# A change to a kernel

A Trainium2 kernel in raw Bass. Each change is traced through the code before it is run; then its result is given, and at the end why.

## The inputs

From the reference program:

~~~python
kernel_name = 'mk_decoder_preln_d2_seqx_r2_93de48'
~~~

The reference program's inputs, by name, type and shape:

~~~text
x: float32 [2, 2048, 512]
ctx_1024: float32 [2, 77, 512]
mask_BxSxS2_ff1: float32 [2, 2048, 77]
L0_attn_Wq: float32 [512, 512]
L0_attn_bq: float32 [512]
L0_attn_Wk: float32 [512, 512]
L0_attn_bk: float32 [512]
L0_attn_Wv: float32 [512, 512]
L0_attn_bv: float32 [512]
L0_xattn_Wq: float32 [512, 512]
L0_xattn_bq: float32 [512]
L0_xattn_Wk: float32 [512, 512]
L0_xattn_bk: float32 [512]
L0_xattn_Wv: float32 [512, 512]
L0_xattn_bv: float32 [512]
L0_ffn_qweights: int32 [6, 512, 512]
L0_ffn_scales: float32 [6, 512, 32]
L0_ffn_biases: float32 [6, 512]
L0_ffn_lora_a: float32 [6, 32, 512]
L0_ffn_lora_b: float32 [6, 512, 32]
L0_ffn_ln_gamma: float32 [3, 512]
L0_ffn_ln_beta: float32 [3, 512]
L1_attn_Wq: float32 [512, 512]
L1_attn_bq: float32 [512]
L1_attn_Wk: float32 [512, 512]
L1_attn_bk: float32 [512]
L1_attn_Wv: float32 [512, 512]
L1_attn_bv: float32 [512]
L1_attn_k_kernel: float32 [512, 1024]
L1_attn_k_D: float32 [512]
L1_attn_ssm_kernel: float32 [512, 1024]
L1_attn_D: float32 [512]
L1_attn_Wo: float32 [512, 512]
L1_attn_bo: float32 [512]
L1_xattn_Wq: float32 [512, 512]
L1_xattn_Wk: float32 [512, 512]
L1_xattn_Wv: float32 [512, 512]
L1_xattn_Wo: float32 [512, 512]
L1_ffn_gate_kernel: float32 [512, 64]
L1_ffn_w0: float32 [64, 512, 1024]
L1_ffn_w1: float32 [64, 512, 1024]
L1_ffn_wo: float32 [64, 1024, 512]
~~~

## The kernel

This version passes the check below. Parts that the changes do not touch are left out, as marked.

~~~python
import numpy as np
import concourse.bass as bass
from concourse import mybir
from contextlib import ExitStack
F32 = mybir.dt.float32
I32 = mybir.dt.int32
U32 = mybir.dt.uint32
ALU = mybir.AluOpType
ACT = mybir.ActivationFunctionType
AX = mybir.AxisListType
P = 128
B, S, D = 2, 2048, 512
N = B * S
KD = D // P
TJ = 4
CH = TJ * P
NC = N // CH
CB = S // CH
SK = 77
# ... lines 20 to 23 left out
    def __init__(self, st, name, per, unit=1, lead=1):
        self.sem = st.sem(name)
# ... lines 26 to 45 left out
    def sem(self, name):
        self.sems.append(self.nc.alloc_semaphore(f"{self.name}_{name}"))
        return self.sems[-1]
    def plain(self, eng):
        eng.sem_inc(self.passed, 1)
# ... lines 51 to 81 left out
    for _ in range(n):
        pe.transpose(bank[:, 0:P], ident[:, :], ident[:, :])
class Front:
    def __init__(self, st, ps, bank, src, x=None, xn=None, xT=None, norm=True, x_in=None):
        self.st, self.src, self.norm = st, src, norm
        self.x = x if x is not None else [st.sb("x0", [P, TJ, D]), st.sb("x1", [P, TJ, D])]
        self.xn = xn if xn is not None else st.sb("xn", [P, 2, TJ, D])
        self.xT = xT if xT is not None else st.sb("xT", [P, 2, KD, CH])
        self.bank, self.ps = bank, ps
# ... lines 91 to 147 left out
    def turn(self, pe, c, p, ident, nb=2):
        for j in range(TJ):
            self.turn_tile(pe, c, p, j, ident, nb)
    def turn_tile(self, pe, c, p, j, ident, nb=2):
# ... lines 152 to 156 left out
        bank = self.ps[:, self.bank + j % nb, :]
# ... lines 158 to 169 left out
def stage_attention(nc, x_in, x_out, ident_d, tri_d, wqT, wkT, wv, bq, bk, bv):
    NJ = S // P
    with Stage(nc, "at") as st:
        ps = st.banks()
        ident = st.sb("ident", [P, P])
# ... lines 175 to 191 left out
        xn = high[:, 2048:].rearrange("p (b j d) -> p b j d", b=2, j=TJ)
# ... lines 193 to 225 left out
        base_done = st.sem("base_done")
# ... lines 227 to 243 left out
        WIDE = [(None, t) for t in range(NJ)] + [(g, it) for g in range(4) for it in range(4 * g, NJ)]
        NW = len(WIDE)
        after = lambda b, g, it: b * NW + WIDE.index((g, it)) + 1
# ... lines 247 to 254 left out
        part = lambda c, j: c * TJ + j + 1
# ... lines 256 to 356 left out
            def evict(b, n):
                g, it = WIDE[n]
                dve.wait_ge(wide_mm, b * NW + n + 1)
                bank = ps[:, 4 + n % 4, :]
                if g is None:
                    dve.tensor_tensor(v[:, it, :], bank, bvB[:, :], ALU.add).then_inc(wide_done, 1)
                    return
                if g == 0:
                    dve.wait_ge(base_done, b * CB + it // TJ + 1)
                else:
                    dve.wait_ge(wide_done, after(b, g - 1, it))
                dve.tensor_tensor(acc[:, it, :], acc[:, it, :], bank, ALU.add).then_inc(wide_done, 1)
# ... lines 369 to 555 left out
    st = Stage(nc, tag, side)
    st.y = st.sb("y", [P, 2, TJ, D]) if edge else None
    st.tail = st.sem("tail")
    st.ident = st.sb("ident", [P, P])
    st.ctxT = st.sb("ctxT", [P, KD, B * SK])
    st.wk = st.sb("wk", [P, KD, D])
    st.wv = st.sb("wv", [P, KD, D])
    st.wq = st.sb("wq", [P, KD, D])
    st.x = st.sb("x", [P, XR, TJ, D])
    st.bias = st.sb("bias", [P, 3, KD])
    st.bvB = st.sb("bvB", [SK, D])
    st.ident_in = st.sem("ident_in")
    st.c_ld = st.sem("c_ld")
    st.k_ld = [st.sem(f"k_ld{k}") for k in range(KD)]
    st.v_ld = st.sem("v_ld")
    st.b_ld = st.sem("b_ld")
    st.q_in = st.sem("q_in")
    st.x_ld = [st.sem(f"x_ld{r}") for r in range(XR)]
# ... lines 574 to 585 left out
    st.early = early
    return st
def stage_cross(nc, st, ahead, nxt, x_in, x_out, mask_d, biased=False, wo=None, xn_out=None):
    HB = H // 2
    U = 2 * TJ
    G = NC * U
# ... lines 592 to 597 left out
    ident, ctxT, wk_s, wv_s, wq_s, x, bias, bvB = st.ident, st.ctxT, st.wk, st.wv, st.wq, st.x, st.bias, st.bvB
    ident_in, c_ld, k_ld, v_ld, b_ld, q_in, x_ld = st.ident_in, st.c_ld, st.k_ld, st.v_ld, st.b_ld, st.q_in, st.x_ld
    with st:
        ps = st.banks()
# ... lines 602 to 608 left out
        xn = st.sb("xn", [P, 2, TJ, D])
# ... lines 610 to 661 left out
        o_done = st.sem("o_done")
        o_mm = st.sem("o_mm")
# ... lines 664 to 666 left out
        part = lambda c, t: c * TJ + t + 1
# ... lines 668 to 682 left out
        def freed(events, n):
            kind, i = events[n]
# ... lines 685 to 897 left out
        def _(act):
# ... lines 899 to 916 left out
            for m in range(KD):
                act.wait_ge(kv_mm, m + 1)
                for h in range(4):
                    q = slice(h * HD, (h + 1) * HD)
                    dst = kblk[q, :, m, h % 2 * SK:(h % 2 + 1) * SK]
# ... lines 922 to 961 left out
        def _(pe):
# ... lines 963 to 979 left out
            def score(g):
# ... lines 981 to 988 left out
                for mm in range(2):
                    m = 2 * half + mm
                    for o in range(2):
                        rows = slice(o * P // 2, (o + 1) * P // 2)
# ... lines 993 to 1063 left out
def open_ffn(nc, side, x_in, ident_d, qw, scT, la, lbT):
    R = la.shape[1]
    st = Stage(nc, "ff", side)
    st.R = R
    st.ident = st.sb("ident", [P, P])
    st.tail = st.sem("tail")
    st.x = st.sb("x", [P, 2, TJ, D])
    st.qi = st.sb("qi", [P, KD, D], I32)
    st.sc = st.sb("sc", [P, KD, D])
    st.la = st.sb("la", [KD * R, 2, P])
    st.lb = st.sb("lb", [KD * R, 2, D])
    st.ident_in = st.sem("ident_in")
    st.x_in = [st.sem("x_in0"), st.sem("x_in1")]
    st.q_in = st.sem("q_in")
    st.lora_in = st.sem("lora_in")
    def load_w(sp, b, i):
# ... lines 1080 to 1083 left out
        if i == 0:
            for k in range(KD):
                rows = slice(k * R, (k + 1) * R)
                sp.dma_start(st.la[rows], la[2 * b:2 * b + 2, :, k * P:(k + 1) * P].rearrange("i r d -> r i d")).then_inc(st.lora_in, 16)
                sp.dma_start(st.lb[rows], lbT[2 * b:2 * b + 2].rearrange("i r d -> r i d")).then_inc(st.lora_in, 16)
# ... lines 1089 to 1092 left out
    st.load_w, st.early = load_w, early
    return st
def stage_ffn(nc, st, nxt, x_in, x_out, bias, gamma, beta):
    NB = 3
    NS = NB * NC
    HK = KD // 2
    HW = D // 2
    ident, x, qi, sc, la_s, lb_s = st.ident, st.x, st.qi, st.sc, st.la, st.lb
    ident_in, x_in_s, q_in, lora_in = st.ident_in, st.x_in, st.q_in, st.lora_in
    with st:
        ps = st.banks()
        xn = st.sb("xn", [P, 2, TJ, D])
        hT = st.sb("hT", [P, KD, N])
        w = st.sb("w", [P, 2, 2, KD, D])
        w_t = st.sb("w_t", [P, 3, HK, HW])
        w_s = st.sb("w_s", [P, 3, HK, HW])
        b0 = st.sb("b0", [P, NB, D])
        b1c = st.sb("b1c", [P, NB, KD])
        gam = st.sb("gam", [P, NB, KD])
        bet = st.sb("bet", [P, NB, KD])
        y = st.sb("y", [P, TJ, D])
        h_s = st.sb("h_s", [P, 2, 4, HK, P])
# ... lines 1115 to 1123 left out
        gT = st.sb("gT", [P, KD, CH])
        g_t = st.sb("g_t", [P, 3, HK, HW])
# ... lines 1126 to 1130 left out
        w_done = st.sem("w_done")
        w_t_done = st.sem("w_t_done")
        w_s_done = st.sem("w_s_done")
        g_t_done = st.sem("g_t_done")
# ... lines 1135 to 1147 left out
        g_mm = st.sem("g_mm")
        g_done = st.sem("g_done")
# ... lines 1150 to 1161 stand in the diff
        LAST = (NB - 1) * NC
        units = [(FIRST, 0, tb) for tb in range(2)]
# ... lines 1164 to 1176 stand in the diff
            if b:
                s = b * NC - 7 + k if i == 0 else b * NC - 3 + 2 * (k // 2)
# ... lines 1179 to 1182 left out
        for s in range(-1, NS):
            for j in TILES:
                ticket(("x", 0, TILES.index(j)) if s < 0 else ("g", s, j))
# ... lines 1186 to 1194 left out
        def side_free(key):
# ... lines 1196 to 1199 left out
            return [{"x": lambda c, j: (hT_set, part(c, j)), "g": lambda s, j: (g_done, seq(s, j)), "l": lambda n: (w_done, n + 1)}[k[0]](*k[1:])]
        def rows(s, u=None):
            c = s % NC
# ... lines 1203 to 1210 stand in the diff
            def load_x(c):
                if c >= 2:
# ... lines 1213 to 1226 left out
            for b in range(NB):
                sp.dma_start(b0[:, b], row(bias[2 * b])).then_inc(rows_in, 16)
                for dst, v in ((b1c, bias[2 * b + 1]), (gam, gamma[b]), (bet, beta[b])):
                    sp.dma_start(dst[:, b], v.rearrange("(k p) -> p k", p=P), allow_slow_non_contiguous=True).then_inc(rows_in, 16)
# ... lines 1231 to 1240 left out
            sp.wait_ge(c21_done, nth(FIRST, NC - 1, 1))
            st.plain(sp)
            sp.dma_start(b0[:, 0], row(bias[2 * NB - 1])).then_inc(b1_in, 16)
# ... lines 1244 to 1246 left out
            for c in range(2):
                sp.dma_start(x[:, c], chunk_rows(x_in, c)).then_inc(x_in_s[c], 16)
# ... lines 1249 to 1261 stand in the diff
                    st.plain(sp)
                    nxt.early(sp)
                if c + 2 < NC:
                    sp.wait_ge(base_done, c + 1)
# ... lines 1266 to 1270 left out
        def _(pool):
# ... lines 1272 to 1295 left out
            def mix_rows(s, tb):
# ... lines 1297 to 1299 left out
                else:
                    for done in chunk_set(s - NC):
                        pool.wait_ge(*done)
                if s:
                    pool.wait_ge(p7_mm, nth(FIRST, s - 1, tb))
                a11, a12 = hT[:, 0:HK, rows(s, tb)], hT[:, HK:KD, rows(s, tb)]
                a21, a22 = hT[:, 0:HK, rows(s, tb + 2)], hT[:, HK:KD, rows(s, tb + 2)]
                pool.tensor_tensor(h_s[:, tb, S1], a21, a22, ALU.add).then_inc(h_s_done, 1)
                pool.wait_ge(h_s_done, n + 1)
                pool.tensor_tensor(h_s[:, tb, S2], h_s[:, tb, S1], a11, ALU.subtract).then_inc(h_s_done, 1)
                pool.wait_ge(h_s_done, n + 2)
                pool.tensor_tensor(h_s[:, tb, S4], a12, h_s[:, tb, S2], ALU.subtract).then_inc(h_s_done, 1)
                pool.wait_ge(h_s_done, n + 3)
                pool.tensor_tensor(h_s[:, tb, S3], a11, a21, ALU.subtract).then_inc(h_s_done, 1)
            def mix_hidden(s):
                n = 4 * s
                if s == 0:
# ... lines 1317 to 1324 stand in the diff
                pool.wait_ge(g_t_done, n + 2)
                pool.tensor_tensor(g_t[:, X2], g22, g12, ALU.subtract).then_inc(g_t_done, 1)
                pool.wait_ge(g_t_done, n + 3)
                pool.tensor_tensor(g_t[:, X4], g21, g_t[:, X2], ALU.subtract).then_inc(g_t_done, 1)
            def base(c):
# ... lines 1330 to 1335 left out
                pool.tensor_tensor(xn[:, c % 2], x[:, c % 2], b0[:, 0, :].unsqueeze(1).to_broadcast([P, TJ, D]), ALU.add).then_inc(base_done, 1)
            rstd(0)
            for tb in range(2):
# ... lines 1339 to 1345 stand in the diff
                if s >= 0 and s + 1 < NS:
                    rstd2(s + 1, 1)
                if s + 2 < NS:
# ... lines 1349 to 1354 left out
                c = s + 2 - LAST
# ... lines 1356 to 1358 left out
        def _(dve):
# ... lines 1360 to 1372 left out
            def dequantise(n):
# ... lines 1374 to 1376 left out
                dst = w[:, b % 2, i, k, :]
                if b == 2 and k == 0:
                    dve.wait_ge(p4_mm, nth(FIRST if i == 0 else SECOND, NC - 1, 1))
                dve.scalar_tensor_tensor(dst, qi[:, k, :], 7.5, sc[:, k, :], ALU.subtract, ALU.mult).then_inc(scaled, 1)
                dve.wait_ge(scaled, n + 1)
                dve.wait_ge(lora_mm, n + 1)
                dve.scalar_tensor_tensor(dst, dst, 1.0 / 7.5, ps[:, lora_bank(n), :], ALU.mult, ALU.add).then_inc(w_done, 1)
            def mix_first(b):
                v = w[:, b % 2, 0]
                b11, b12, b21, b22 = v[:, 0:HK, lo], v[:, 0:HK, hi], v[:, HK:KD, lo], v[:, HK:KD, hi]
                dve.wait_ge(w_done, KD * (2 * b + 1))
                if b:
                    dve.wait_ge(p4_mm, nth(FIRST, b * NC - 1, 1))
                dve.tensor_tensor(w_t[:, X3], b22, b12, ALU.subtract).then_inc(w_t_done, 1)
                dve.wait_ge(w_t_done, 4 * b + 1)
                dve.tensor_tensor(b12, b12, b11, ALU.subtract).then_inc(w_t_done, 1)
                dve.wait_ge(w_t_done, 4 * b + 2)
# ... lines 1394 to 1399 stand in the diff
                dve.wait_ge(w_done, KD * (2 * b + 2))
                if b:
                    dve.wait_ge(p4_mm, nth(SECOND, b * NC - 1, 1))
                dve.tensor_tensor(w_s[:, X3], a11, a21, ALU.subtract).then_inc(w_s_done, 1)
                dve.wait_ge(w_s_done, 4 * b + 1)
                dve.tensor_tensor(a21, a21, a22, ALU.add).then_inc(w_s_done, 1)
                dve.wait_ge(w_s_done, 4 * b + 2)
                dve.tensor_tensor(w_s[:, X2], a21, a11, ALU.subtract).then_inc(w_s_done, 1)
                dve.wait_ge(w_s_done, 4 * b + 3)
                dve.tensor_tensor(w_s[:, X4], a12, w_s[:, X2], ALU.subtract).then_inc(w_s_done, 1)
            def hidden_stats(s, j):
                n = nth(FIRST, s, j % 2)
                dve.wait_ge(c11_done if j < 2 else c21_done, n)
                dve.wait_ge(c12_done if j < 2 else c22_done, n)
# ... lines 1414 to 1421 left out
            def work(g, slot):
                kind, s, tb = units[g]
                if kind == FIRST:
                    c = s + 2
                    if s == 0 and slot == 0:
                        for n in at_step[-1][2 * tb:2 * tb + 2]:
                            dequantise(n)
                    if tb == 0 and s == 1 and slot == 0:
                        hidden_stats(0, 3)
                        hidden_moments(0, 1)
                    if tb == 0 and s == 1 and slot == 0:
                        row_stats(2, 2)
                        row_stats(2, 3)
                        row_moments(2)
                    if tb == 1 and s == 1 and slot == 0:
                        mix_second(0)
                    if tb == 0 and c < NC:
                        row_stats(c, slot // 2)
                    if tb == 1:
                        hidden_stats(s, slot)
                    if tb == 1 and slot == 2:
                        hidden_moments(s, 0)
                        if s == 0:
# ... lines 1445 to 1450 stand in the diff
                        if slot == 0:
                            hidden_stats(s + 1, 1)
                        if slot == 2:
                            hidden_stats(s + 1, 3)
                            hidden_moments(s + 1, 1)
                            if s in (NC - 2, 2 * NC - 2):
                                mix_first(s // NC + 1)
                    if tb == 1 and c < NC:
                        row_stats(c, 2 + slot // 2)
                    if tb == 1 and slot == 2:
                        if c < NC:
                            row_moments(c)
                        for n in at_step.get(s, ()):
                            dequantise(n)
            def places(g):
# ... lines 1466 to 1497 stand in the diff
                plus_bias(g, d22, e, 1, 1).then_inc(c22_set, 1)
                dve.wait_ge(p6_mm, n)
# ... lines 1500 to 1523 stand in the diff
            for n in range(KD // 2):
# ... lines 1525 to 1529 left out
                dequantise(n)
# ... lines 1531 to 1540 stand in the diff
                p = c % 2
                act.wait_ge(rs_done, 2 * c + 2)
                if c >= 2:
                    act.wait_ge(x_mm, part(c - 2, TJ - 1))
                for j in range(TJ):
                    act.activation(xn[:, p, j, :], x[:, p, j, :], ACT.Identity,
# ... lines 1547 to 1553 left out
            def keep(c, j):
                act.wait_ge(x_mm, part(c, j))
                act.activation(hT[:, :, rows(c, j)], ps[:, side_bank(("x", c, j)), :].rearrange("p (k t) -> p k t", k=KD), ACT.Copy).then_inc(hT_set, 1)
            def gelu(s, j):
# ... lines 1558 to 1567 stand in the diff
                i.then_inc(g_done, 1)
            normalise(0)
# ... lines 1570 to 1574 left out
            for s in range(-1, NS):
                for j in TILES:
# ... lines 1577 to 1580 left out
                for tb in range(2):
# ... lines 1582 to 1584 left out
                    if s + 1 < NS and (s >= 0 or tb == 1):
# ... lines 1586 to 1588 left out
        def _(pe):
# ... lines 1590 to 1593 left out
            def turn(c, j):
                pe.wait_ge(xn_done, part(c, j))
                bank = side(("x", c, j))
                for k in range(KD):
                    i = pe.transpose(bank[:, k * P:(k + 1) * P], xn[:, c % 2, j, k * P:(k + 1) * P], ident[:, :])
# ... lines 1599 to 1612 left out
            def product(bank, lhs, rhs, first):
                for k in range(HK):
                    i = pe.matmul(bank[:, 0:HW], lhs[:, k], rhs[:, k], start=first and k == 0, stop=k == HK - 1, skip_group_check=not first)
# ... lines 1616 to 1657 stand in the diff
                    if slot == 0 and s == 0:
                        for n in at_step[-1][2 * tb:2 * tb + 2]:
                            lora(n)
                    if tb == 0 and s:
                        for j in (TILES[0:2], TILES[2:3], TILES[3:4])[slot]:
                            turn_g(s - 1, j)
                    if slot == 2 and s == 0:
                        for j in (2 * tb, 2 * tb + 1):
                            turn(1, j)
                else:
                    if slot == 1 - tb and s + 2 < NC:
                        for j in (2 * tb, 2 * tb + 1):
                            turn(s + 2, j)
                    if slot == 1 and tb == 1:
                        for n in at_step.get(s, ()):
                            lora(n)
# ... lines 1674 to 1680 stand in the diff
                    if kind == FIRST:
                        if b == 0:
                            pe.wait_ge(hT_set, part(s, TJ - 1))
                        else:
                            for done in chunk_set(s - NC):
                                pe.wait_ge(*done)
                        if s % NC == 0:
                            pe.wait_ge(w_done, KD * (2 * b + 1))
                    else:
# ... lines 1690 to 1703 stand in the diff
                        pe.wait_ge(w_t_done, 4 * (b + 1))
                elif tb == 0:
                    pe.wait_ge(g_t_done, 4 * s + 2)
                    if s % NC == 0:
                        pe.wait_ge(w_s_done, 4 * (b + 1))
                product(eb, *op[5], True).then_inc(p5_mm, 1)
                side_work(g, 1)
                if kind == FIRST:
                    pe.wait_ge(h_s_done, 4 * (2 * s + tb) + 2)
                elif tb == 0:
                    pe.wait_ge(g_t_done, 4 * s + 3)
                pe.wait_ge(c11_set, n)
                product(ab, *op[6], False).then_inc(p6_mm, 1)
# ... lines 1717 to 1748 stand in the diff
            turn_idle(pe, ps[:, 6], ident, 12)
# ... lines 1750 to 1762 stand in the diff
    st.ident = st.sb("ident", [P, P])
    st.x0 = st.sb("x0", [P, TJ, D])
    st.ident_in = st.sem("ident_in")
    st.x_in = [st.sem("x_in0"), st.sem("x_in1")]
# ... lines 1767 to 1769 left out
    st.early = early
    return st
def stage_project(nc, st, nxt, x_in, outs, ws, biases):
# ... lines 1773 to 1776 left out
    HK = KD // 2
    UC = 4
    W = NC * UC
    ident, ident_in = st.ident, st.ident_in
    with st:
        ps = st.banks()
# ... lines 1783 to 1785 left out
        t_s = st.sb("t", [P, 4, HK, NH])
        s_s = st.sb("s", [P, 2, 4, HK, CH // 2])
# ... lines 1788 to 1794 left out
        p1_mm, p2_mm, p3_mm, p4_mm, p5_mm, p6_mm, p7_mm = (st.sem(f"p{i}_mm") for i in range(1, 8))
        c11_set, c12_set, c22_set = st.sem("c11_set"), st.sem("c12_set"), st.sem("c22_set")
        c11_done, c12_done, c21_done, c22_done = (st.sem(f"c{i}_done") for i in (11, 12, 21, 22))
# ... lines 1798 to 1855 left out
        def _(dve):
# ... lines 1857 to 1889 left out
            def c21(g):
                c, tb, n = unit(g)
                dve.wait_ge(p4_mm, g + 1)
                dve.tensor_tensor(y[:, c % 2, tb + 2, low(n)], ps[:, g % 2, 0:NPC], bias[:, low(n)], ALU.add).then_inc(c21_done, 1)
            def evict(g):
                c, tb, n = unit(g)
                p, q, slot = c % 2, g % 2, g % UC * 3
                a, b, e = ps[:, q, 0:NPC], ps[:, 2 + q, 0:NPC], ps[:, 4 + q, 0:NPC]
                y11, y12, y22 = y[:, p, tb, low(n)], y[:, p, tb, high(n)], y[:, p, tb + 2, high(n)]
                if g % UC == 0 and c >= 2:
                    dve.wait_ge(stored[p], 16 * 2 * M * (c // 2))
                dve.wait_ge(p1_mm, g + 1)
                dve.tensor_tensor(y11, a, bias[:, low(n)], ALU.add).then_inc(c11_set, 1)
                if g:
                    c21(g - 1)
                    ahead(c + 1, slot)
                else:
                    spare(T2)
                dve.wait_ge(p2_mm, g + 1)
                dve.wait_ge(c11_set, g + 1)
                dve.tensor_tensor(y11, b, y11, ALU.add).then_inc(c11_done, 1)
                if g:
                    ahead(c + 1, slot + 1)
                dve.wait_ge(p5_mm, g + 1)
                dve.tensor_tensor(y22, e, bias[:, high(n)], ALU.add).then_inc(c22_set, 1)
                if g == 0:
                    spare(T3)
                dve.wait_ge(p6_mm, g + 1)
                dve.tensor_tensor(y12, a, bias[:, high(n)], ALU.add).then_inc(c12_set, 1)
                if g == 0:
                    spare(T4)
                dve.wait_ge(p3_mm, g + 1)
                dve.wait_ge(c12_set, g + 1)
                dve.tensor_tensor(y12, e, y12, ALU.add).then_inc(c12_done, 1)
                dve.wait_ge(p7_mm, g + 1)
                dve.wait_ge(c22_set, g + 1)
                dve.tensor_tensor(y22, a, y22, ALU.add).then_inc(c22_done, 1)
                for i in range(0 if g == 0 else slot + 2, slot + 3):
                    ahead(c + 1, i)
# ... lines 1929 to 1932 left out
            b11, b12, b21, b22 = wl[:, 0:HK, :], wh[:, 0:HK, :], wl[:, HK:, :], wh[:, HK:, :]
# ... lines 1934 to 1948 left out
        def _(pe):
# ... lines 1950 to 1952 left out
            def product(bank, lhs, rhs, first):
                for k in range(HK):
                    i = pe.matmul(bank[:, 0:NPC], lhs[:, k], rhs[:, k], start=first and k == 0, stop=k == HK - 1, skip_group_check=not first)
                return i
            def rows(c, tb, right, lower):
                at = (tb + 2 * lower) * P
                return f.xT[:, c % 2, HK * right:HK * right + HK, at:at + P]
            def mixed(c, tb, s):
                return s_s[:, c % 2, s, :, tb * P:(tb + 1) * P]
            def p4(g):
                c, tb, n = unit(g)
                if g == 0:
                    pe.wait_ge(t_done, 4)
                pe.wait_ge(c22_done, g + 1)
                product(ps[:, g % 2], rows(c, tb, 1, 1), t_s[:, T4, :, low(n)], False).then_inc(p4_mm, 1)
# ... lines 1968 to 2010 left out
RES = 16
RT = 64
RORDER = list(range(0, RES, 2)) + list(range(1, RES, 2))
def transform_tables():
    j = np.arange(RES)
    t = np.arange(RT)
    lo = P // RES
# ... lines 2018 to 2041 left out
    st = Stage(nc, "cv", side)
    st.split = st.sb("split", [P, 2, P])
    st.fwd = st.sb("fwd", [P, RES, 2, RT])
    st.inv = st.sb("inv", [P, RES // 2, 2, P])
    st.join = st.sb("join", [P, 2, P])
    st.gain = st.sb("gain", [1, D // CW, 2, CW])
    st.xin = st.sb("xin", [P, 2, UN, CW])
    st.gain_in = st.sem("gain_in")
    st.tab_in = [st.sem(n) for n in ("split_in", "fwd_in", "inv_in", "join_in")]
    st.x_in = [st.sem("x_in0"), st.sem("x_in1")]
# ... lines 2052 to 2060 left out
    st.early = early
    return st
def stage_conv(nc, st, k_in, v_in, kv_d, y_out, kkT, ssT):
# ... lines 2064 to 2076 left out
    with st:
        ps = st.banks()
# ... lines 2079 to 2105 left out
        units = [("split", 0, u) for u in range(8)]
        slot_units = {}
        for n in range(NST + 1):
            for q in range(4):
                mine = []
                if q < 2 and n + 1 < NST:
                    mine = [("split", n + 1, 4 * q + u) for u in range(4)]
                if q >= 2 and n and is_seg[n - 1]:
                    mine = [("join", n - 1, 2 * (q - 2) + u) for u in range(2)]
                slot_units[n, q] = range(len(units), len(units) + len(mine))
                units += mine
        unit_at = {u: a for a, u in enumerate(units)}
# ... lines 2118 to 2146 left out
        def _(sp):
# ... lines 2148 to 2186 left out
            def store(n):
# ... lines 2188 to 2190 left out
                dst = kv_d if steps[n][1] == 0 else y_out
# ... lines 2192 to 2208 left out
            last = sum(is_seg)
# ... lines 2210 to 2212 left out
        def _(act):
            def take(a):
                kind, n, u = units[a]
# ... lines 2216 to 2219 left out
                if kind == "split":
                    if n and u % 4 == 0:
                        prior = n - 1
# ... lines 2223 to 2315 left out
        def _(pe):
            def aux(a):
                kind, n, u = units[a]
# ... lines 2319 to 2321 left out
                if kind == "split":
# ... lines 2323 to 2327 left out
                    rows = xin[:, n % 2, 2 * (u % 4):2 * (u % 4) + 2, :].rearrange("p i d -> p (i d)")
                    i = pe.matmul(bank, split[:, u // 4, :], rows, start=True, stop=True)
                else:
# ... lines 2331 to 2334 left out
                    for q in range(2):
                        rows = vt[:, e % 2, q, 2 * u:2 * u + 2, :].rearrange("p i d -> p (i d)")
# ... lines 2337 to 2351 left out
            def back(n, q):
# ... lines 2353 to 2356 left out
                for u in range(2):
                    for ri in range(2):
                        for o in range(2):
                            rows = slice(o * RT, (o + 1) * RT)
# ... lines 2361 to 2380 left out
        ps = st.banks()
        out = st.sb("out", [P, 2, TJ, D])
        ident = st.sb("ident", [P, P])
# ... lines 2384 to 2396 left out
        o_mm = st.count("o_mm", TJ)
        o_done = st.count("o_done", TJ)
# ... lines 2399 to 2409 left out
            def rows(c, p):
                sp.wait_ge(*xb_done(c - 2))
                st.plain(sp)
                sp.dma_start(xr[:, p], chunk_rows(x_in, c)).then_inc(x_ld[p], 16)
# ... lines 2414 to 2505 left out
NE, FF = 64, 1024
NTL = N // P
G = 64
# ... lines 2509 to 2511 left out
NSLOT = 2 * N // G + NE
# ... lines 2513 to 2524 left out
    st = Stage(nc, tag, side)
    st.tail = st.sem("tail")
    st.x0 = st.sb("x0", [P, TJ, D])
    st.ident = st.sb("ident", [P, P])
    st.gate = st.sb("gate", [P, KD, NE])
    st.before = st.sb("before", [P, P])
    st.iota = st.sb("iota", [P, NE])
    st.region = st.sb("region", [P, NE])
    st.step_buf = st.sb("step_buf", [P, NE])
    st.tiles = st.sb("tiles", [HALF, NG])
    st.token = st.sb("token", [P, NTL])
    st.pad = st.sb("pad", [P, SPAN * G * 2 // P])
    st.consts_in = st.sem("consts_in")
    st.x_in = [st.sem(f"x_in{r}") for r in range(RX)]
# ... lines 2539 to 2542 left out
        for dst, src in ((st.ident, ident_d), (st.before, before_d), (st.token, token_d), (st.tiles, tiles_d)):
            sp.dma_start(dst[:, :], src).then_inc(st.consts_in, 16)
        for dst, src in ((st.iota, iota_d), (st.region, region_d), (st.step_buf, buf_d), (st.pad, pad_d)):
            sp.dma_start(dst[:, :], src.to_broadcast([P, src.shape[1]])).then_inc(st.consts_in, 16)
    st.early = early
# ... lines 2548 to 2551 left out
    ident, gate_s, before, iota, region, step_buf, tiles, token, pad = st.ident, st.gate, st.before, st.iota, st.region, st.step_buf, st.tiles, st.token, st.pad
    consts_in, x_in = st.consts_in, st.x_in
    part = lambda c, t: c * TJ + t + 1
    with st:
        ps = st.banks()
# ... lines 2557 to 2561 left out
        work = st.sb("work", E3)
        oh = st.sb("oh", [P, 2, 2] + E3[1:])
        both = st.sb("both", [P, 2, TJ + 1, NE])
# ... lines 2565 to 2588 left out
        last = st.sb("last", [1, 1 + 2 * NE], I32)
# ... lines 2590 to 2830 left out
    st = Stage(nc, tag, side)
    st.ident = st.sb("ident", [P, P])
    st.part = st.sb("part", [P, 2])
    st.own = st.sb("own", [1, 3 * NSLOT + 1 + 2 * NE], I32)
    st.own_in = st.sem("own_in")
    st.raw = st.sb("raw", [P, 4, 2])
    st.raw_x = st.sb("raw_x", [P, 4, G // LANES, 2])
    st.raw_in = [st.sem(f"raw_in{p}") for p in range(4)]
    st.raw_x_in = [st.sem(f"raw_x_in{p}") for p in range(4)]
    st.shelf = [st.sb(f"shelf{n}", [P, NBUF, KD * FF]) for n in range(3)]
    st.consts_in = st.sem("consts_in")
    st.w_in = [st.sem(f"w{n}_in") for n in range(3)]
# ... lines 2843 to 2859 left out
    st.shelve, st.early, st.entry, st.fetch = shelve, early, entry, fetch
    return st
def stage_experts(nc, st, xn_d, table, out_d):
    XH = G // LANES
    HJ = FQ // P
    FC = FF // P
    NS = NSLOT
    ident, part, own, shelf, consts_in, w_in = st.ident, st.part, st.own, st.shelf, st.consts_in, st.w_in
    raw, raw_in, raw_x, raw_x_in, entry, own_in = st.raw, st.raw_in, st.raw_x, st.raw_x_in, st.entry, st.own_in
    with st:
        ps = st.banks()
# ... lines 2871 to 2873 left out
        w_s = [st.sb(f"w{n}", [P, KD * FF]) for n in range(3)]
# ... lines 2875 to 3119 left out
    def rows(name, n=N, w=D, dt=F32):
        return nc.dram_tensor(name, (n, w), dt).ap()
# ... lines 3122 to 3172 left out
~~~

## The check

Each version is built for the chip and then run in the instruction-level simulator with its race detector on. The run must end, and the outputs must be finite and agree with the reference within bounds. A version can fail by a data race, a semaphore race, a deadlock, NaN or inf, wrong values, a read of memory that it has not written, or a refusal by the build. The simulator fills memory that was never written with NaN and refuses most reads of bytes that still belong to an earlier tile. The race detector takes semaphore waits and drains, with what follows from them, as order. Queue order serves between TensorE's matmuls and transposes, except in the row-tile case below; on another engine it does not order a compute instruction's write after an earlier compute instruction's read, whatever the distance. It also counts as data races, when nothing orders them, two engines on one PSUM bank and 32-partition quadrant, reads included; two matmuls from different row tiles of one tiling mode into one bank and quadrant; and two Pool instructions in which different Q7 cores both read or both write the same 16 partitions, the cores being counted from each operand's start partition. A wait on an engine's compute instruction covers its earlier compute instructions. Most reads of SBUF or PSUM bytes last written under another tensor's name are refused, padding included.

## Change 1, to the kernel above

~~~diff
--- before.py
+++ after.py
@@ -1150,12 +1150,10 @@
         p1_mm, p2_mm, p3_mm, p4_mm, p5_mm, p6_mm, p7_mm = (st.sem(f"p{i}_mm") for i in range(1, 8))
         c11_set, c12_set, c22_set = st.sem("c11_set"), st.sem("c12_set"), st.sem("c22_set")
         c11_done, c12_done, c21_done, c22_done = (st.sem(f"c{i}_done") for i in (11, 12, 21, 22))
-        o_mm = st.sem("o_mm")
-        o_done = st.sem("o_done")
         base_done = st.sem("base_done")
         stored = [st.sem("stored0"), st.sem("stored1")]
         block = st.ctx.enter_context(nc.Block())
-        FIRST, SECOND, WHOLE = range(3)
+        FIRST, SECOND, THIRD = range(3)
         X2, X3, X4 = range(3)
         S1, S2, S4, S3 = range(4)
         TILES = (0, 2, 1, 3)
@@ -1164,13 +1162,12 @@
         for s in range(NS):
             if s + 1 < NS:
                 units += [(FIRST, s + 1, tb) for tb in range(2)]
-            units += [(SECOND if s < LAST else WHOLE, s, tb) for tb in range(2)]
+            units += [(SECOND if s < LAST else THIRD, s, tb) for tb in range(2)]
         unit_at = {u: g for g, u in enumerate(units)}
-        fast_before = [sum(k != WHOLE for k, _, _ in units[:g]) for g in range(len(units) + 1)]
-        nth = lambda kind, s, tb: fast_before[unit_at[kind, s, tb]] + 1
+        nth = lambda kind, s, tb: unit_at[kind, s, tb] + 1
+        second = lambda s: SECOND if s < LAST else THIRD
         part = lambda s, u: s * TJ + u + 1
         seq = lambda s, j: s * TJ + TILES.index(j) + 1
-        whole_part = lambda s, u: (s - LAST) * TJ + u + 1
         QUARTERS = [(b, i, k) for b in range(NB) for i in range(2) for k in range(KD)]
         at_step = {-1: list(range(KD, 2 * KD))}
         for n, (b, i, k) in enumerate(QUARTERS):
@@ -1203,8 +1200,8 @@
             return slice(c * CH, (c + 1) * CH) if u is None else slice(c * CH + u * P, c * CH + (u + 1) * P)
         lora_bank = lambda n: n if n < KD else side_bank(("l", n))
         lo, hi = slice(0, HW), slice(HW, D)
-        def chunk_set(s):
-            n = nth(SECOND, s, 1)
+        def chunk_set(s, tb=1):
+            n = nth(second(s), s, tb)
             return [(c11_done, n), (c12_done, n), (c22_done, n), (c21_done, n)]
         @block.sync
         def _(sp):
@@ -1249,13 +1246,15 @@
             for c in range(NC):
                 s = LAST + c
                 if c < NC - 1:
-                    sp.wait_ge(o_done, whole_part(s, TJ - 1))
-                    st.plain(sp)
+                    for done in chunk_set(s):
+                        sp.wait_ge(*done)
+                        st.plain(sp)
                     sp.dma_start(chunk_rows(x_out, c), xn[:, c % 2]).then_inc(stored[c % 2], 16)
                 else:
-                    for u in range(TJ):
-                        sp.wait_ge(o_done, whole_part(s, u))
-                        st.plain(sp)
+                    for u in TILES:
+                        for done in chunk_set(s, u % 2):
+                            sp.wait_ge(*done)
+                            st.plain(sp)
                         sp.dma_start(chunk_rows(x_out, c)[:, u, :], xn[:, c % 2, u, :]).then_inc(nxt.tail, 16)
                 if c == NC - 3:
                     sp.wait_ge(stored[0], 16)
@@ -1317,8 +1316,18 @@
                     pool.wait_ge(st.tail, 16 * TJ)
                 pool.wait_ge(g_done, part(s, TJ - 1))
                 if s:
-                    pool.wait_ge(p4_mm, nth(SECOND, s - 1, 1))
+                    pool.wait_ge(p4_mm, nth(second(s - 1), s - 1, 1))
                 g11, g12, g21, g22 = gT[:, 0:HK, lo], gT[:, 0:HK, hi], gT[:, HK:KD, lo], gT[:, HK:KD, hi]
+                if s >= LAST:
+                    g21, g12 = g12, g21
+                    pool.tensor_tensor(g_t[:, X3], g11, g21, ALU.subtract).then_inc(g_t_done, 1)
+                    pool.wait_ge(g_t_done, n + 1)
+                    pool.tensor_tensor(g21, g21, g22, ALU.add).then_inc(g_t_done, 1)
+                    pool.wait_ge(g_t_done, n + 2)
+                    pool.tensor_tensor(g_t[:, X2], g21, g11, ALU.subtract).then_inc(g_t_done, 1)
+                    pool.wait_ge(g_t_done, n + 3)
+                    pool.tensor_tensor(g_t[:, X4], g12, g_t[:, X2], ALU.subtract).then_inc(g_t_done, 1)
+                    return
                 pool.tensor_tensor(g_t[:, X3], g22, g12, ALU.subtract).then_inc(g_t_done, 1)
                 pool.wait_ge(g_t_done, n + 1)
                 pool.tensor_tensor(g12, g12, g11, ALU.subtract).then_inc(g_t_done, 1)
@@ -1339,7 +1348,7 @@
                 mix_rows(0, tb)
             rstd(1)
             for s in range(-1, NS):
-                if 0 <= s < LAST:
+                if s >= 0:
                     mix_hidden(s)
                 if s + 1 < NS:
                     rstd2(s + 1, 0)
@@ -1394,6 +1403,19 @@
                 dve.tensor_tensor(w_t[:, X2], b22, b12, ALU.subtract).then_inc(w_t_done, 1)
                 dve.wait_ge(w_t_done, 4 * b + 3)
                 dve.tensor_tensor(w_t[:, X4], b21, w_t[:, X2], ALU.subtract).then_inc(w_t_done, 1)
+            def mix_third():
+                b = NB - 1
+                v = w[:, b % 2, 1]
+                b11, b12, b21, b22 = v[:, 0:HK, lo], v[:, 0:HK, hi], v[:, HK:KD, lo], v[:, HK:KD, hi]
+                dve.wait_ge(w_done, KD * 2 * NB)
+                dve.wait_ge(p4_mm, nth(SECOND, LAST - 1, 1))
+                dve.tensor_tensor(w_s[:, X3], b22, b12, ALU.subtract).then_inc(w_s_done, 1)
+                dve.wait_ge(w_s_done, 4 * b + 1)
+                dve.tensor_tensor(b12, b12, b11, ALU.subtract).then_inc(w_s_done, 1)
+                dve.wait_ge(w_s_done, 4 * b + 2)
+                dve.tensor_tensor(w_s[:, X2], b22, b12, ALU.subtract).then_inc(w_s_done, 1)
+                dve.wait_ge(w_s_done, 4 * b + 3)
+                dve.tensor_tensor(w_s[:, X4], b21, w_s[:, X2], ALU.subtract).then_inc(w_s_done, 1)
             def mix_second(b):
                 v = w[:, b % 2, 1]
                 a11, a21, a12, a22 = v[:, 0:HK, lo], v[:, 0:HK, hi], v[:, HK:KD, lo], v[:, HK:KD, hi]
@@ -1445,6 +1467,8 @@
                             hidden_stats(0, 1)
                         if s - 1 == NC:
                             mix_second(1)
+                        if s - 1 == LAST:
+                            mix_third()
                 else:
                     c = s + 3
                     if tb == 0 and s + 1 < NS:
@@ -1466,32 +1490,44 @@
                 kind, s, tb = units[g]
                 if kind == FIRST:
                     return [y[:, tb + 2 * r, half_] for r in range(2) for half_ in (lo, hi)]
+                if kind == THIRD:
+                    return [xn[:, s % 2, tb + 2 * r, half_] for r in range(2) for half_ in (lo, hi)]
                 first = rows(s).start
                 return [hT[:, tb + 2 * r, first + h * HW:first + (h + 1) * HW] for r in range(2) for h in range(2)]
             def plus_bias(g, dst, bank, right, lower):
                 kind, s, tb = units[g]
                 if kind == FIRST:
                     return dve.tensor_tensor(dst, bank, b0[:, s // NC, hi if right else lo], ALU.add)
+                if kind == THIRD:
+                    return dve.tensor_tensor(dst, bank, dst, ALU.add)
                 u = tb + 2 * lower
                 return dve.scalar_tensor_tensor(dst, bank, b1c[:, s // NC, u:u + 1], dst, ALU.add, ALU.add)
             def c21(g):
-                dve.wait_ge(p4_mm, fast_before[g] + 1)
+                dve.wait_ge(p4_mm, g + 1)
+                if units[g][0] == THIRD:
+                    dve.wait_ge(c11_done, g + 1)
                 plus_bias(g, places(g)[2], ps[:, g % 2, 0:HW], 0, 1).then_inc(c21_done, 1)
             def evict(g):
                 kind, s, tb = units[g]
-                n = fast_before[g] + 1
+                n = g + 1
                 a, b, e = ps[:, g % 2, 0:HW], ps[:, 2 + g % 2, 0:HW], ps[:, 4 + g % 2, 0:HW]
                 d11, d12, d21, d22 = places(g)
                 dve.wait_ge(p1_mm, n)
                 if kind == FIRST and s:
                     dve.wait_ge(g_mm, seq(s - 1, tb))
+                if kind == THIRD and tb == 0:
+                    dve.wait_ge(base_done, s - LAST + 1)
                 plus_bias(g, d11, a, 0, 0).then_inc(c11_set, 1)
-                if g and units[g - 1][0] != WHOLE:
+                if g:
                     c21(g - 1)
                 work(g, 0)
                 dve.wait_ge(p2_mm, n)
                 dve.wait_ge(c11_set, n)
-                dve.tensor_tensor(d11, b, d11, ALU.add).then_inc(c11_done, 1)
+                if kind == THIRD:
+                    both = xn[:, s % 2, tb::2, lo]
+                    dve.tensor_tensor(both, ps[:, 2 + g % 2, :].rearrange("p (r d) -> p r d", r=2), both, ALU.add).then_inc(c11_done, 1)
+                else:
+                    dve.tensor_tensor(d11, b, d11, ALU.add).then_inc(c11_done, 1)
                 dve.wait_ge(p5_mm, n)
                 if kind == FIRST and s:
                     dve.wait_ge(g_mm, seq(s - 1, tb + 2))
@@ -1500,24 +1536,17 @@
                 plus_bias(g, d12, a, 1, 0).then_inc(c12_set, 1)
                 dve.wait_ge(p3_mm, n)
                 dve.wait_ge(c12_set, n)
-                dve.tensor_tensor(d12, e, d12, ALU.add).then_inc(c12_done, 1)
+                if kind == THIRD:
+                    dve.wait_ge(c22_set, n)
+                    both = xn[:, s % 2, tb::2, hi]
+                    dve.tensor_tensor(both, ps[:, 4 + g % 2, :].rearrange("p (r d) -> p r d", r=2), both, ALU.add).then_inc(c12_done, 1)
+                    dve.wait_ge(c12_done, n)
+                else:
+                    dve.tensor_tensor(d12, e, d12, ALU.add).then_inc(c12_done, 1)
                 dve.wait_ge(p7_mm, n)
                 dve.wait_ge(c22_set, n)
                 dve.tensor_tensor(d22, a, d22, ALU.add).then_inc(c22_done, 1)
                 work(g, 2)
-            def evict_whole(g):
-                _, s, tb = units[g]
-                c = s - LAST
-                for i in range(2):
-                    u = 2 * tb + i
-                    dve.wait_ge(o_mm, whole_part(s, u))
-                    if u == 0:
-                        dve.wait_ge(base_done, c + 1)
-                    o = xn[:, c % 2, u, :]
-                    dve.tensor_tensor(o, ps[:, 2 * i + g % 2, :], o, ALU.add).then_inc(o_done, 1)
-                    if i == 0 and units[g - 1][0] != WHOLE:
-                        c21(g - 1)
-                    work(g, 2 * i)
             for j in range(TJ):
                 row_stats(0, j)
             row_moments(0)
@@ -1531,10 +1560,8 @@
             mix_first(0)
             dve.wait_ge(rows_in, 16 * 12)
             for g in range(len(units)):
-                if units[g][0] == WHOLE:
-                    evict_whole(g)
-                else:
-                    evict(g)
+                evict(g)
+            c21(len(units) - 1)
         @block.scalar
         def _(act):
             def normalise(c):
@@ -1558,10 +1585,7 @@
                 b = s // NC
                 act.wait_ge(g_mm, seq(s, j))
                 if s and j == TILES[0]:
-                    if s - 1 < LAST:
-                        act.wait_ge(p4_mm, nth(SECOND, s - 1, 1))
-                    else:
-                        act.wait_ge(o_mm, whole_part(s - 1, TJ - 1))
+                    act.wait_ge(p4_mm, nth(second(s - 1), s - 1, 1))
                 for k in range(KD):
                     i = act.activation(gT[:, k, j * P:(j + 1) * P], ps[:, side_bank(("g", s, j)), k * P:(k + 1) * P], ACT.Gelu,
                                        bias=bet[:, b, k:k + 1], scale=gam[:, b, k:k + 1])
@@ -1616,42 +1640,32 @@
                 return i
             def operands(g):
                 kind, s, tb = units[g]
-                v = w[:, s // NC % 2, kind]
+                v = w[:, s // NC % 2, min(kind, SECOND)]
                 mine, next_ = slice(tb * P, (tb + 1) * P), slice(HW + tb * P, HW + (tb + 1) * P)
                 if kind == FIRST:
                     h = lambda k, u: hT[:, k:k + HK, rows(s, u)]
                     return {1: (h(0, tb), v[:, 0:HK, lo]), 2: (h(HK, tb), v[:, HK:KD, lo]), 4: (h(HK, tb + 2), w_t[:, X4]),
                             5: (h_s[:, tb, S1], v[:, 0:HK, hi]), 6: (h_s[:, tb, S2], w_t[:, X2]),
                             3: (h_s[:, tb, S4], v[:, HK:KD, hi]), 7: (h_s[:, tb, S3], w_t[:, X3])}
+                if kind == THIRD:
+                    return {1: (gT[:, 0:HK, mine], v[:, 0:HK, lo]), 2: (gT[:, HK:KD, mine], v[:, HK:KD, lo]), 4: (gT[:, HK:KD, next_], w_s[:, X4]),
+                            5: (gT[:, 0:HK, next_], v[:, 0:HK, hi]), 6: (g_t[:, X2, :, mine], w_s[:, X2]),
+                            3: (g_t[:, X4, :, mine], v[:, HK:KD, hi]), 7: (g_t[:, X3, :, mine], w_s[:, X3])}
                 return {1: (v[:, 0:HK, mine], gT[:, 0:HK, lo]), 2: (v[:, HK:KD, mine], gT[:, HK:KD, lo]), 4: (v[:, HK:KD, next_], g_t[:, X4]),
                         5: (v[:, 0:HK, next_], gT[:, 0:HK, hi]), 6: (w_s[:, X2, :, mine], g_t[:, X2]),
                         3: (w_s[:, X4, :, mine], gT[:, HK:KD, hi]), 7: (w_s[:, X3, :, mine], g_t[:, X3])}
             def p4(g):
                 kind, s, tb = units[g]
-                if kind == SECOND and tb == 0:
+                if kind != FIRST and tb == 0:
                     pe.wait_ge(g_t_done, 4 * s + 4)
-                pe.wait_ge(c22_done, fast_before[g] + 1)
+                pe.wait_ge(c22_done, g + 1)
                 product(ps[:, g % 2], *operands(g)[4], False).then_inc(p4_mm, 1)
-            def bank_a_free(g):
-                if g < 2:
-                    return
-                kind, s, tb = units[g - 2]
-                if kind == WHOLE:
-                    pe.wait_ge(o_done, whole_part(s, 2 * tb))
-                else:
-                    pe.wait_ge(c21_done, fast_before[g - 2] + 1)
-            def bank_b_free(g):
-                if g < 2:
-                    return
-                kind, s, tb = units[g - 2]
-                if kind == WHOLE:
-                    pe.wait_ge(o_done, whole_part(s, 2 * tb + 1))
-                else:
-                    pe.wait_ge(c11_done, fast_before[g - 2] + 1)
-            def bank_e_free(g):
-                prior = [h for h in range(g - 2, -1, -2) if units[h][0] != WHOLE]
-                if prior:
-                    pe.wait_ge(c12_done, fast_before[prior[0]] + 1)
+            def residual(g, k, bank):
+                _, s, tb = units[g]
+                for q in range(TJ):
+                    i = pe.matmul(bank[:, q * P:(q + 1) * P], hT[:, k + q % HK, rows(s, tb + q // HK * 2)], ident[:, :],
+                                  start=q >= HK, stop=True, skip_group_check=True)
+                return i
             def side_work(g, slot):
                 kind, s, tb = units[g]
                 if kind == FIRST:
@@ -1674,7 +1688,7 @@
             def fast(g):
                 kind, s, tb = units[g]
                 b = s // NC
-                n = fast_before[g] + 1
+                n = g + 1
                 ab, bb, eb = ps[:, g % 2], ps[:, 2 + g % 2], ps[:, 4 + g % 2]
                 op = operands(g)
                 if tb == 0:
@@ -1690,14 +1704,20 @@
                         pe.wait_ge(g_done, part(s, TJ - 1))
                         if s % NC == 0:
                             pe.wait_ge(w_done, KD * (2 * b + 2))
-                bank_a_free(g)
+                if g >= 2:
+                    pe.wait_ge(c21_done, g - 1)
                 product(ab, *op[1], True).then_inc(p1_mm, 1)
-                if g and units[g - 1][0] != WHOLE:
+                if g and units[g] != (THIRD, NS - 1, 0):
                     p4(g - 1)
                 side_work(g, 0)
-                bank_b_free(g)
-                product(bb, *op[2], True).then_inc(p2_mm, 1)
-                bank_e_free(g)
+                if g >= 2:
+                    pe.wait_ge(c11_done, g - 1)
+                last = product(bb, *op[2], True)
+                if kind == THIRD:
+                    last = residual(g, 0, bb)
+                last.then_inc(p2_mm, 1)
+                if g >= 2:
+                    pe.wait_ge(c12_done, g - 1)
                 if kind == FIRST:
                     pe.wait_ge(h_s_done, 4 * (2 * s + tb) + 1)
                     if s % NC == 0 and tb == 0:
@@ -1717,32 +1737,17 @@
                 side_work(g, 2)
                 if kind == FIRST:
                     pe.wait_ge(h_s_done, 4 * (2 * s + tb) + 3)
+                elif kind == THIRD and tb == 0:
+                    pe.wait_ge(g_t_done, 4 * s + 4)
                 pe.wait_ge(c22_set, n)
-                product(eb, *op[3], False).then_inc(p3_mm, 1)
+                last = product(eb, *op[3], False)
+                if kind == THIRD:
+                    last = residual(g, HK, eb)
+                last.then_inc(p3_mm, 1)
                 if kind == FIRST:
                     pe.wait_ge(h_s_done, 4 * (2 * s + tb) + 4)
                 pe.wait_ge(c12_set, n)
                 product(ab, *op[7], False).then_inc(p7_mm, 1)
-            def whole(g):
-                _, s, tb = units[g]
-                b = s // NC
-                if tb == 0:
-                    pe.wait_ge(g_done, part(s, TJ - 1))
-                    if s % NC == 0:
-                        pe.wait_ge(w_done, KD * (2 * b + 2))
-                for i in range(2):
-                    u = 2 * tb + i
-                    bank = ps[:, 2 * i + g % 2, :]
-                    (bank_b_free if i else bank_a_free)(g)
-                    for k in range(KD):
-                        pe.matmul(bank, gT[:, k, u * P:(u + 1) * P], w[:, b % 2, 1, k, :], start=k == 0, stop=False)
-                    for k in range(KD):
-                        o = pe.matmul(bank[:, k * P:(k + 1) * P], hT[:, k, rows(s, u)], ident[:, :], start=False, stop=k == KD - 1)
-                    o.then_inc(o_mm, 1)
-                    if i == 0:
-                        if units[g - 1][0] != WHOLE:
-                            p4(g - 1)
-                        side_work(g, 0)
             for n in range(KD):
                 lora(n)
             pe.wait_ge(ident_in, 16)
@@ -1750,13 +1755,12 @@
             for j in range(TJ):
                 turn(0, j)
             for g in range(len(units)):
-                if units[g][:2] == (WHOLE, NS - 1) and units[g][2] == 0:
+                if units[g] == (THIRD, NS - 1, 0):
+                    p4(g - 1)
                     for j in TILES:
                         turn_g(NS - 1, j)
-                if units[g][0] == WHOLE:
-                    whole(g)
-                else:
-                    fast(g)
+                fast(g)
+            p4(len(units) - 1)
 def open_project(nc, tag, side, x_in, ident_d, ws):
     st = Stage(nc, tag, side)
     st.tail = st.sem("tail")
~~~

### Trace

1. The diff, hunk by hunk.
 - Setup: `o_mm` and `o_done` go, `WHOLE` becomes `THIRD`, and `nth` becomes the unit index plus 1.
 - `chunk_set` takes `tb` and serves both kinds. SP now waits on it before each store.
 - `mix_hidden` gains a branch for `s >= LAST` on `gT` and `g_t`, and Pool calls it for every s.
 - `mix_third` writes `w_s` and part of `w`. `work` calls it at `s - 1 == LAST`.
 - `places`, `plus_bias`, `c21` and `evict` gain THIRD paths on `xn`. `evict_whole` goes and a final `c21` is added.
 - `gelu` waits on `p4_mm` for every s from 1 on.
 - PE gains THIRD operands, `residual`, a final `p4`, and an early `p4` before the last chunk. `whole` and the `bank_*_free` helpers go.

2. Counts. N = 4096, CH = 512, NC = 8, NB = 3, NS = 24, LAST = 16. There are 96 units, g = 0..95. The order starts F0, F0, F1, F1, S0, S0, and ends F23 (90, 91), T22 (92, 93), T23 (94, 95). Every unit now passes through `evict` and `fast`, so each of p1..p7 and each c-semaphore rises once per unit and g + 1 is the right count. `c21` and `p4` run one unit late, each closed by a call after its loop. The counts hold.

3. Is the algebra of the third product right? After `g21, g12 = g12, g21`, g21 is `gT[:, 0:HK, hi]` (second token half, A21) and g12 is A12.
 - Pool forms X3 = A11−A21, then g21 = A21+A22, X2 = g21−A11, X4 = A12−X2.
 - `mix_third` forms X3 = B22−B12, b12 = B12−B11, X2 = B22−b12, X4 = B21−X2.
 - The operands give p1 = A11B11, p2 = A12B21, p5 = (A21+A22)(B12−B11), p6 = X2·X2, p3 = X4·B22, p7 = X3·X3, p4 = A22·X4.
 - Bank a holds p1, then adds p6, p7 and p4. Outputs: c11 = p1+p2, c12 = p1+p6+p5+p3, c22 = p1+p6+p7+p5, c21 = p1+p6+p7+p4.
 These are the Winograd sums, with signs consistent.

4. Does `residual` destroy the product in its bank? In bank b, `product(bb, ..., True)` sets bits on columns 0..255. The matmuls for q = 0, 1 have `start=q >= HK` False and add hT chunks 0 and 1 for row tb. Those for q = 2, 3 start at columns 256 and 384. The Trainium skill's PSUM page says a first_mm clears the bits of the whole bank but no data, so columns 0..255 keep their sums, and nothing accumulates there afterwards. In bank e, p5 and then p3 accumulate before the residual, and the next write there is a fresh start. Column order is chunks k, k+1 of row tb, then of row tb+2, which fits `"p (r d) -> p r d"` against `xn[:, s % 2, tb::2, lo]` (rows tb and tb+2). In e, k = HK gives the hi half.

5. Is each residual added once, with DVE hazards ordered? On T16, tb 0: d11 = base + p1 after `base_done` 1. After `c11_set`, `both` adds p2 and the residual to d11, and the residual to d21. `c21` waits `c11_done` g+1 before adding bank a to d21. d22 takes p5 (`c22_set`) and d12 takes p1+p6 (`c12_set`). The hi `both` waits both semaphores, then `c12_done` is waited before d22 takes bank a. Every read-after-write on DVE has its semaphore, which the skill's VectorE page says the pipeline flush does not replace. Each instruction has one PSUM input and one SBUF input.

6. Could PE and DVE meet in a bank? For a: p6 waits `c11_set`, p7 waits `c12_set`, p4 waits `c22_done`, and the next use waits `c21_done` at g−1, meaning unit g−2. For b: `c11_done` g−1 covers the whole-bank read. For e: p3 and its residual wait `c22_set`, and the next p5 waits `c12_done` g−1. The full-bank reads wait `p2_mm` and `p3_mm`, which now sit on the last residual matmul. No overlap is left.

7. Are the mixes ordered against PE? `mix_third` runs in DVE's F17, tb 1, before T16. It waits `w_done` 24, and the last quarters are dequantised by S15. It waits `p4_mm` for S15, tb 1, which PE issues in F17, tb 0. Its `w_s_done` values run 9..12 and PE waits 12 before p5 of T16. Only b12 is changed in place; p1 and p2 read b11 and b21. On Pool, g21 is changed after X3 (wait n+1) and read by p5 after 4s+2. p6 waits 4s+3, and the new wait of 4s+4 precedes p3, which reads X4. gelu(s+1) overwrites `gT` after p4 of tb 1, which itself follows 4s+4, so Pool's reads are covered too.

8. Does Pool deadlock? At s = 16 it runs `mix_hidden(16)`, the row mixing, and later the printed `c = s + 2 - LAST` leads to base(2); the body of that wait is left out. A store of T16 needs c21 of T16, tb 1, done in evict of F18 after p1, which needs no base(2). p5 of F18 needs `mix_rows(18)`, whose call falls in the left-out lines under `if s + 2 < NS`, printed ahead of base. No cycle shows in the printed lines.

9. The end. Without an exception, gelu(23) would wait p4 of unit 93 while PE waited g_done(23). The line `p4(g - 1)` before `turn_g` issues it; its `c22_done` 94 comes from evict(93), which needs nothing later from PE. The `p4` in fast(94) is skipped, so none runs twice. fast(95) waits `c21_done` 94, met in evict(94). p4(95) then waits `c22_done` 96, and the last `c21` waits `p4_mm` 96.

10. Side work and stores. THIRD now runs slots 1 and 2 of `side_work`: `s + 2 < NC` is false, and `at_step` reaches 13 + 2 = 15 at most, so no extra lora is issued. SP waits all four done-counts, so `xn` is complete. In the last chunk, rows 0 and 2 wait unit 94, rows 1 and 3 unit 95. `hT` rows for the residual were waited through `chunk_set(s - NC)` in the matching FIRST unit. No new allocation appears.

11. The riskiest access is the residual matmul with start inside a bank that holds finished sums. It is closed by `start=q >= HK` with the clearing of bits only, and by `p2_mm` and `p3_mm` on the last matmul. No fault was found; the forecast is a pass, the left-out lines of Pool's loop and of `base` being the remaining uncertainty.

Verdict before the run: it passes the check (chance of passing: 87 in 100).

### Result

The version passed the check. It also gave the right result on a Trainium2 chip.

## Why change 1 passed

A near version failed with a data race:

~~~text
RaceCondition: Single-core race (core 0)
READ(ff_g_t) without proper synchronization with prior op WRITE(ff_g_t) which is Pool instruction #559, but this READ is only synchronized with Pool instructions through #558.
Prior Instruction I-8471 :  PL TensorTensor wait:S[ff_g_t_done]>=67 out=[dt.float32@ff_g_t_set+1024:[[1536, 128], [1, 512]]] in=[dt.float32@ff_gT_set+1024:[[2048, 128], [512, 2], [1, 256]], dt.float32@ff_g_t_set:[[1536, 128], [1, 512]]] op=AluOpType.subtract  update:S[ff_g_t_done]++1
[cut]
~~~

From that version to this one:

~~~diff
--- before.py
+++ after.py
@@ -1708,5 +1708,5 @@
                     pe.wait_ge(c21_done, g - 1)
                 product(ab, *op[1], True).then_inc(p1_mm, 1)
-                if g:
+                if g and units[g] != (THIRD, NS - 1, 0):
                     p4(g - 1)
                 side_work(g, 0)
@@ -1738,4 +1738,6 @@
                 if kind == FIRST:
                     pe.wait_ge(h_s_done, 4 * (2 * s + tb) + 3)
+                elif kind == THIRD and tb == 0:
+                    pe.wait_ge(g_t_done, 4 * s + 4)
                 pe.wait_ge(c22_set, n)
                 last = product(eb, *op[3], False)
@@ -1755,4 +1757,5 @@
             for g in range(len(units)):
                 if units[g] == (THIRD, NS - 1, 0):
+                    p4(g - 1)
                     for j in TILES:
                         turn_g(NS - 1, j)
~~~

The easiest place to break is the read of Pool's X4. In the SECOND product `g_t[:, X4]` is the operand of p4, and `p4` waits `g_t_done` for `4 * s + 4`. The THIRD product swaps the roles: p3 reads `g_t[:, X4, :, mine]`, and p3 of tb 0 is issued before the next unit reaches that wait in `p4`. The new `elif kind == THIRD and tb == 0: pe.wait_ge(g_t_done, 4 * s + 4)` closes it. For tb 1, the previous unit's `p4` has already waited before p3.

The near version lacks that line in the hunk at p3. Its message names a Pool subtract, I-8471, that waits `ff_g_t_done>=67`, and 67 is 4·16 + 3, so s = 16 = LAST. It writes `ff_g_t` at element 1024, which is slot X4 = 2 of 512 elements each. The reader was ordered only through Pool instruction #558, which fits the wait of `4 * s + 3` before p6. The message does not print the reading instruction; it is likely p3 of T16, tb 0.

The deciding rule comes from the message and the check: a cross-engine read needs a wait that covers the producing write. The architecture page of the Trainium skill also says engines synchronize only through semaphores. The near version on a chip: not run.

The trace in hindsight. The forecast was right. Step 7 decided it: "the new wait of 4s+4 precedes p3, which reads X4" is the very line whose absence raced, with 4·16 + 4 = 68 against the 67 that p6 waits for. Step 11 ranks the start flag in `residual` as riskiest; the simulator pass and the right result on the chip agree with its closing. Step 8 left the body of `base` and part of Pool's loop unread, and the result settles that no deadlock arises there.

To carry over. When a new product form moves a mixed operand to an earlier multiply, recompute for each multiply the semaphore count that covers the slot it now reads, since a wait placed for the old order can come after the new read.
